# A change to a kernel

A Trainium2 kernel in raw Bass. Each change is traced through the code before it is run; then its result is given, and at the end why.

## The inputs

From the reference program:

~~~python
kernel_name = 'mk_decoder_postln_d2_seqx_r8_7a09f6'
~~~

The reference program's inputs, by name, type and shape:

~~~text
x: float32 [64, 64, 128]
ctx_1024: float32 [64, 64, 128]
mask_BxS2_bk0: bool [64, 64]
L0_attn_w_qkv: float32 [128, 384]
L0_attn_w_proj: float32 [128, 128]
L0_attn_b_proj: float32 [128]
L0_xattn_Wq: float32 [128, 128]
L0_xattn_Wk: float32 [128, 128]
L0_xattn_Wv: float32 [128, 128]
L0_xattn_Wo: float32 [128, 128]
L0_xattn_bo: float32 [128]
L0_ffn_fast_b: float32 [16, 16]
L0_ffn_w_fc: float32 [512, 128]
L0_ffn_w_proj: float32 [128, 512]
L0_ffn_u: float32 [512, 16]
L0_ffn_v: float32 [16, 128]
L0_ffn_gate: float32 []
L1_attn_Wq: float32 [128, 2048]
L1_attn_Wk: float32 [128, 2048]
L1_attn_Wv: float32 [128, 2048]
L1_attn_Wo: float32 [1024, 128]
L1_attn_lq1: float32 [64]
L1_attn_lk1: float32 [64]
L1_attn_lq2: float32 [64]
L1_attn_lk2: float32 [64]
L1_xattn_g1: float32 [128]
L1_xattn_b1: float32 [128]
L1_xattn_g2: float32 [128]
L1_xattn_b2: float32 [128]
L1_xattn_Wq: float32 [128, 1024]
L1_xattn_Wkv: float32 [128, 2048]
L1_xattn_Wout: float32 [1024, 128]
L1_ffn_router_w: float32 [128, 8]
L1_ffn_w1: float32 [8, 128, 512]
L1_ffn_b1: float32 [8, 512]
L1_ffn_w2: float32 [8, 512, 128]
L1_ffn_b2: float32 [8, 128]
~~~

## The kernel

This version passes the check below. Parts that the changes do not touch are left out, as marked.

~~~python
from contextlib import ExitStack
import concourse.bass as bass
from concourse import mybir
F32 = mybir.dt.float32
BF16 = mybir.dt.bfloat16
I32 = mybir.dt.int32
U8 = mybir.dt.uint8
U32 = mybir.dt.uint32
ALU = mybir.AluOpType
ACT = mybir.ActivationFunctionType
AX = mybir.AxisListType
P = 128
B, S, D = 64, 64, 128
NPAIR = B * S // P
# ... lines 15 to 18 left out
FF = 512
E, CAP = 8, 512
DUMP = E * CAP
REC = D + E + 1
VW = 2 * HD0 + 2
LAMBDA = 0.8
def wait(eng, sem, count):
    if not isinstance(count, int) or count > 0:
        eng.wait_ge(sem, count)
def bcast_rows(ap, rows=P):
    return bass.AP(ap.tensor, ap.offset, [[0, rows]] + list(ap.ap))
class Core:
    def __init__(self, nc, ctx):
        self.nc, self.ctx, self.sems = nc, ctx, {}
        self.psum = ctx.enter_context(nc.psum_tensor("bank", [P, 8, 512], F32))
        self.bank = [self.psum[:, n, :] for n in range(8)]
        self.ident = self.sb("ident", [P, P], F32)
# ... lines 36 to 38 left out
    def sb(self, name, shape, dt=F32, ctx=None):
        return (ctx or self.ctx).enter_context(self.nc.sbuf_tensor(name, shape, dt))
    def sem(self, name, ctx):
        handle = self.nc.alloc_semaphore(name)
        if ctx not in self.sems:
            self.sems[ctx] = []
            ctx.callback(self.give_back, ctx)
        self.sems[ctx].append(handle)
        return handle
# ... lines 48 to 91 left out
def low_head_phase(core, tag, x_in, kv_in, x_out, loads, transposed, causal, early):
    nc = core.nc
    cross = kv_in is not None
    with ExitStack() as ctx:
        def sb(name, shape, dt=F32):
            return core.sb(f"{tag}_{name}", shape, dt, ctx)
        def sem(name):
            return core.sem(f"{tag}_{name}", ctx)
# ... lines 100 to 124 left out
        ps_v, ps_x = ps_t[0], ps_t[1]
# ... lines 126 to 139 left out
        z_done, stats_done, mv_done, rstd_done, y_done = (sem("z_done"), sem("stats_done"), sem("mv_done"),
# ... lines 141 to 415 left out
    NT, R = FF // P, u.shape[1]
# ... lines 417 to 423 left out
def feed_forward_phase(core, x_in, x_out, loads):
    nc = core.nc
    NT = FF // P
# ... lines 427 to 429 left out
    R = low_rank.tile["fb"].shape[1]
    with ExitStack() as ctx:
        def sb(name, shape, dt=F32):
            return core.sb(f"ffn_{name}", shape, dt, ctx)
        def sem(name):
            return core.sem(f"ffn_{name}", ctx)
# ... lines 436 to 515 left out
        ps_x, ps_out = core.bank[0], core.bank[1]
# ... lines 517 to 519 left out
        xt_done, xT_ready, h_done, relu_done, sq_done, out_done = (sem("xt_done"), sem("xT_ready"), sem("h_done"),
                                                                   sem("relu_done"), sem("sq_done"), sem("out_done"))
        z_done, stats_done, mv_done, veps_done, rstd_done, y_done = (
            sem("z_done"), sem("stats_done"), sem("mv_done"), sem("veps_done"), sem("rstd_done"), sem("y_done"))
# ... lines 524 to 552 left out
        def _(pe):
            def slot(g, k, m, on):
# ... lines 555 to 560 left out
                if here(on, g, 0):
                    wait(pe, xT_ready, g + 1)
                    for t in range(NT):
                        wait(pe, relu_done, NT * (g - 1) + t + 1)
                        nc.tensor.matmul(ps_h[t][:, 0:GP * P], w_hidden[:, t * P:(t + 1) * P], xT[:, m % 2, :],
                                         start=True, stop=True).then_inc(h_done, 1)
                if here(on, g, -1):
                    wait(pe, sq_done, NT * g)
                    wait(pe, z_done, g - 1)
# ... lines 570 to 576 left out
        def _(act):
            def slot(g, k, m, on):
                if here(on, g, 1):
                    wait(act, xt_done, g + 2)
                    wait(act, h_done, NT * g)
                    nc.scalar.activation(xT[:, (m + 1) % 2, :], ps_x[:, 0:GP * P], ACT.Copy).then_inc(xT_ready, 1)
                if here(on, g, 0):
                    wait(act, sq_done, NT * (g - 1))
                    for t in range(NT):
                        wait(act, h_done, NT * g + t + 1)
# ... lines 587 to 589 left out
        def _(dve):
            def slot(g, k, m, on):
# ... lines 592 to 597 left out
                if here(on, g, -1):
                    o = (m + 1) % 2
                    wait(dve, out_done, g)
                    nc.vector.tensor_tensor(z[:, o, :, :], x[:, (m + 3) % 4, :, :],
                                            ps_out[:, 0:GP * P].rearrange("p (n d) -> p n d", n=GP), ALU.add)\
                        .then_inc(z_done, 1)
                    wait(dve, z_done, g)
# ... lines 605 to 631 left out
class EarlyWeights:
# ... lines 633 to 638 left out
    def start(self, eng):
        for n, w in enumerate(self.sources[:3]):
            eng.dma_start(self.raw[:, n, :, :].rearrange("p t d -> p (t d)"), w).then_inc(self.loaded[n], 16)
        eng.dma_start(self.wo[:, :, :], self.sources[3].rearrange("(t p) d -> p t d", p=P)).then_inc(self.wo_loaded, 16)
def head_product_weights(core, tag, pairs_of_heads, early, scores_first, w_score, w_vo):
    nc = core.nc
    NT = pairs_of_heads
    NQ = NT // 4
    with ExitStack() as own:
        def sb(name, shape):
            return core.sb(f"{tag}w_{name}", shape, F32, own)
        def sem(name):
            return core.sem(f"{tag}w_{name}", own)
# ... lines 652 to 658 left out
        def _(pe):
# ... lines 660 to 670 left out
            for m, (kind, q, par) in enumerate(prods):
                wait(pe, prod_copied, m - 3)
                rows = slice(par * HD1, (par + 1) * HD1)
# ... lines 674 to 691 left out
        def _(dve):
            for m, (kind, q, par) in enumerate(prods):
# ... lines 694 to 701 left out
                nc.vector.tensor_scalar(dst, src, by, None, ALU.mult).then_inc(prod_copied, 1)
def diff_weights(core, early, w_score, wv2, lam):
    nc = core.nc
    NT, NQ = H1, H1 // 4
    with ExitStack() as own:
        def sb(name, shape):
            return core.sb(f"diffw_{name}", shape, F32, own)
        def sem(name):
            return core.sem(f"diffw_{name}", own)
# ... lines 711 to 720 left out
        def _(sp):
            for n, v in enumerate(lam):
                sp.dma_start(lam_in[:, n, :], bcast_rows(v)).then_inc(lam_loaded, 16)
            sp.wait_ge(lam_loaded, 64)
        @block.tensor
        def _(pe):
# ... lines 727 to 734 left out
            for m in range(2 * NQ):
# ... lines 736 to 738 left out
                rows = slice(par * HD1, (par + 1) * HD1)
# ... lines 740 to 745 left out
        def _(act):
# ... lines 747 to 752 left out
            nc.scalar.activation(lam_exp[:, :], lam_dot[:, :], ACT.Exp).then_inc(lam_exp_done, 1)
        @block.vector
        def _(dve):
# ... lines 756 to 759 left out
            nc.vector.tensor_reduce(lam_dot[:, :], lam_prod[:, :, :], AX.X, ALU.add).then_inc(lam_dot_done, 1)
            for m in range(2 * NQ):
# ... lines 762 to 765 left out
                nc.vector.tensor_scalar(dst, src, float(HD1) ** -0.5, None, ALU.mult).then_inc(prod_copied, 1)
# ... lines 767 to 777 left out
def differential_attention_phase(core, x_in, x_out, cat_out, ctx_in, a, early):
# ... lines 779 to 783 left out
    with ExitStack() as ctx:
        def sb(name, shape, dt=F32):
            return core.sb(f"diff_{name}", shape, dt, ctx)
        def sem(name):
            return core.sem(f"diff_{name}", ctx)
# ... lines 789 to 819 left out
        z_done, y_done, lat_n_done, lat_g_done, lat_done = (sem("z_done"), sem("y_done"), sem("lat_n_done"),
# ... lines 821 to 839 left out
        def rows(t, i):
            return t[bass.ds(i, 1), :, :].rearrange("o p d -> p (o d)")
        @block.sync
        def _(sp):
            def store_cat(i, at, tile, sem_):
                for b in range(2):
                    sp.dma_start(cat_out[bass.ds(2 * i + b, 1), at:at + S, :].rearrange("o p d -> p (o d)"),
                                 tile[b * S:(b + 1) * S, :]).then_inc(sem_, 16)
# ... lines 848 to 853 left out
            def pair(i, par):
                if more(i):
                    sp.wait_ge(xt_done, i + 1)
                    sp.dma_start(x_t[:, :], rows(x_in, i + 1)).then_inc(x_loaded, 16)
                if have(i, 1):
                    wait(sp, z_done, i - 1)
                    sp.dma_start(x_res[:, :], rows(x_in, i - 1)).then_inc(res_loaded, 16)
                if have(i):
# ... lines 862 to 865 left out
                    if more(i):
                        sp.dma_start(ctx_t[:, :], rows(ctx_in, i + 1)).then_inc(ctx_loaded, 16)
                if have(i, 2):
                    sp.wait_ge(y_done, i - 1)
                    sp.dma_start(rows(x_out, i - 2), y[:, :]).then_inc(y_stored, 16)
# ... lines 871 to 873 left out
            sp.dma_start(x_t[:, :], rows(x_in, 0)).then_inc(x_loaded, 16)
            sp.dma_start(ctx_t[:, :], rows(ctx_in, 0)).then_inc(ctx_loaded, 16)
            for n, name in enumerate(("L1_xattn_g1", "L1_xattn_b1", "L1_xattn_g2", "L1_xattn_b2")):
                sp.dma_start(gb[:, n, :], bcast_rows(a[name])).then_inc(gb_loaded, 16)
            pairs(sp, pair)
            sp.wait_ge(y_stored, 16 * NPAIR)
            sp.wait_ge(lat_stored, 32 * NPAIR)
            sp.wait_ge(ctx_stored, 32 * NPAIR)
        @block.tensor
        def _(pe):
            def transpose_x(i):
                pe.wait_ge(x_loaded, 16 * (i + 1))
                wait(pe, k_copied, 8 * i)
                nc.tensor.transpose(ring[0][:, 0:P], x_t[:, :], core.ident[:, :]).then_inc(xt_done, 1)
# ... lines 888 to 977 left out
        def _(act):
# ... lines 979 to 988 left out
            def exps(n, d, part):
                act.wait_ge(sub_done, 2 * n + part + 1)
                cols = prob[:, d, LO:WIDE] if part == 0 else prob[:, d, 0:LO]
                nc.scalar.activation(cols, cols, ACT.Exp).then_inc(exp_done, 1)
# ... lines 993 to 1025 left out
        def _(dve):
# ... lines 1027 to 1048 left out
            def sums(n, d):
                dve.wait_ge(exp_done, 2 * n + 1)
                wait(dve, p_done, 2 * (n - 1))
                nc.vector.tensor_reduce(row_sum[:, d, 1, :],
                                        prob[:, d, LO:WIDE].rearrange("p (th h t) -> p h th t", th=2, h=HS),
                                        AX.XY, ALU.add).then_inc(sum_done, 1)
            def sums_low(n, d):
                dve.wait_ge(exp_done, 2 * n + 2)
                nc.vector.tensor_reduce(row_sum[:, d, 0, :], prob[:, d, 0:LO].rearrange("p (h t) -> p h t", h=HS),
                                        AX.X, ALU.add).then_inc(sum_done, 1)
                dve.wait_ge(sum_done, 2 * n + 2)
                nc.vector.reciprocal(inv_sum[:, d, :, :], row_sum[:, d, :, :]).then_inc(inv_done, 1)
            def pair(i, par):
                for d in range(2):
# ... lines 1063 to 1066 left out
                    if d == 0 and have(i, 2):
                        dve.wait_ge(res_loaded, 16 * (i - 1))
                        dve.wait_ge(wo_done, i - 1)
                        nc.vector.scalar_tensor_tensor(out=z[:, :], in0=ring[1][:, 0:D], scalar=1.0 - LAMBDA,
                                                       in1=x_res[:, :], op0=ALU.mult, op1=ALU.add).then_inc(z_done, 1)
                    if d == 1 and have(i, 2):
                        dve.wait_ge(rstd_done[0], i - 1)
                        wait(dve, y_stored, 16 * (i - 2))
                        nc.vector.tensor_scalar(y[:, :], z[:, :], mean_var[:, 0, 0:1], rstd[:, 0:1], ALU.subtract,
                                                ALU.mult).then_inc(y_done, 1)
# ... lines 1077 to 1087 left out
                    if d == 0:
                        if have(i, 2):
                            dve.wait_ge(z_done, i - 1)
# ... lines 1091 to 1098 left out
                    if d == 1:
# ... lines 1100 to 1104 left out
                        if have(i):
                            dve.wait_ge(rstd_done[2], i + 1)
                            wait(dve, ctx_stored, 32 * i)
                            nc.vector.tensor_scalar(ctx_n[:, :], ctx_t[:, :], mean_var[:, 2, 0:1], rstd[:, 2:3],
                                                    ALU.subtract, ALU.mult).then_inc(ctx_n_done, 1)
# ... lines 1110 to 1120 left out
                    if d == 1 and have(i, 2):
                        dve.wait_ge(rstd_done[1], i - 1)
                        wait(dve, lat_stored, 32 * (i - 2))
                        nc.vector.tensor_scalar(lat[:, :], y[:, :], mean_var[:, 1, 0:1], rstd[:, 1:2], ALU.subtract,
                                                ALU.mult).then_inc(lat_n_done, 1)
# ... lines 1126 to 1130 left out
        def _(pool):
# ... lines 1132 to 1135 left out
            def scale_shift(tile, m, normed, scaled, done, count):
                pool.wait_ge(normed, count)
                nc.gpsimd.tensor_tensor(tile[:, :], tile[:, :], gb[:, m, :], ALU.mult).then_inc(scaled, 1)
                pool.wait_ge(scaled, count)
                nc.gpsimd.tensor_tensor(tile[:, :], tile[:, :], gb[:, m + 1, :], ALU.add).then_inc(done, 1)
            def normalize(n, d):
                pool.wait_ge(inv_done, n + 1)
                nc.gpsimd.tensor_tensor(prob[:, d, 0:2 * LO].rearrange("p (g t) -> p g t", t=L),
                                        prob[:, d, 0:2 * LO].rearrange("p (g t) -> p g t", t=L),
                                        inv_sum[:, d, :, :].rearrange("p a h -> p (a h)")[:, :, None]
                                        .to_broadcast([P, 2 * HS, L]), ALU.mult).then_inc(p_done, 1)
# ... lines 1147 to 1169 left out
def latent_attention_phase(core, x_in, out_rows, cat, mask, a, early, route, xe):
    nc = core.nc
    NCH = 4 * NPAIR
    T = 2 * S
    L = S // 2
    with ExitStack() as ctx:
        def sb(name, shape, dt=F32):
            return core.sb(f"lat_{name}", shape, dt, ctx)
        def sem(name):
            return core.sem(f"lat_{name}", ctx)
        w_score, w_vo = sb("w_score", [P, H1, D]), sb("w_vo", [P, 2, H1 // 2, D])
        head_product_weights(core, "lat", H1 // 2, early, "q", w_score, w_vo)
        mask_sb, mask_bias = sb("mask", [P, B, S], U8), sb("mask_bias", [P, B, S], BF16)
        c_t, c_rep = sb("c_t", [P, 2, D]), sb("c_rep", [P, 2, 4, D])
        x_res = sb("x_res", [P, D])
        catT = sb("catT", [P, 2, 2, T])
        query = sb("query", [P, 2, 2, 4, S])
        prob = sb("prob", [P, 2, 4, T])
        probT = sb("probT", [P, 2, 4, 4, T])
        ctxT = sb("ctxT", [P, H1, 2, S])
        neg_max, row_sum, inv_sum = sb("neg_max", [P, 2, 4]), sb("row_sum", [P, 2, 4]), sb("inv_sum", [P, 2, 4])
        z, y = sb("z", [P, D]), sb("y", [P, D])
        stats, mean_var, rstd = sb("stats", [P, 6]), sb("mean_var", [P, 2]), sb("rstd", [P, 1])
        ps_g, ps_s, ps_x = core.bank[0], [core.bank[2], core.bank[3]], core.bank[1]
        ps_c = core.bank[4:8]
        ps_o = ps_c[0][:, 0:D]
        NB1 = E * FF // P
        b1_raw, router = sb("b1_raw", [NB1, P]), sb("router", [P, E])
        zeros = sb("zeros", [P, 8, REC])
# ... lines 1199 to 1215 stand in the diff
                                                                sem("rank_done"), sem("dest_done"))
        mask_loaded, mask_done = sem("mask_loaded"), sem("mask_done")
        ct_loaded, rep_loaded, res_loaded, out_stored = (sem("ct_loaded"), sem("rep_loaded"), sem("res_loaded"),
                                                         sem("out_stored"))
        yst_done, ymv_done, yveps_done, yrstd_done, yn_done, token_done = (
            sem("yst_done"), sem("ymv_done"), sem("yveps_done"), sem("yrstd_done"), sem("yn_done"), sem("token_done"))
# ... lines 1222 to 1224 left out
        inv_done, p_done, pT_done = sem("inv_done"), sem("p_done"), sem("pT_done")
        c_done, even_copied, odd_copied, o_done = (sem("c_done"), sem("even_copied"), sem("odd_copied"), sem("o_done"))
        z_done, st_done, mv_done, veps_done, rstd_done, y_done = (
            sem("z_done"), sem("st_done"), sem("mv_done"), sem("veps_done"), sem("rstd_done"), sem("y_done"))
        block = ctx.enter_context(nc.Block())
# ... lines 1230 to 1238 stand in the diff
                pair(i, i % 2)
        def rows(t, i):
            return t[bass.ds(i, 1), :, :].rearrange("o p d -> p (o d)")
        def evicted(r):
            return ctxT[:, :, :, :].rearrange("p (g e) b (f s) -> p e f b g s", e=2, f=2)[:, r // 2, r % 2, :, :, :]
        @block.sync
        def _(sp):
            def load_c(i):
                sp.dma_start(c_t[:, :, :], cat[bass.ds(2 * i, 2), :, :].rearrange("b t d -> t b d")).then_inc(ct_loaded, 16)
            def load_rep(i):
                src = cat[bass.ds(2 * i, 2), :, :].rearrange("b (tq p) d -> p (b tq) d", p=L)
# ... lines 1250 to 1252 left out
            def pair(i, par):
                if live(i) and live(i + 1):
                    sp.wait_ge(ct_done, i + 1)
                    load_c(i + 1)
                if live(i - 4):
                    sp.wait_ge(yn_done, i - 3)
                    sp.dma_start(out_rows[bass.ds(P * (i - 4), P), :], y_n[:, :]).then_inc(out_stored, 16)
                if live(i - 1):
                    wait(sp, c_done, i - 1)
                    load_rep(i - 1)
                if live(i - 2):
                    wait(sp, z_done, i - 2)
                    sp.dma_start(x_res[:, :], rows(x_in, i - 2)).then_inc(res_loaded, 16)
            sp.dma_start(mask_sb[:, :, :].rearrange("p b s -> p (b s)"), bcast_rows(mask.rearrange("b s -> (b s)")))\
                .then_inc(mask_loaded, 16)
            load_c(0)
            sp.dma_start(router[:, :], a["L1_ffn_router_w"]).then_inc(r_loaded, 16)
            sp.dma_start(b1_raw[:, :], a["L1_ffn_b1"].rearrange("e (t p) -> (e t) p", p=P)).then_inc(r_loaded, 16)
            sp.wait_ge(zeros_done, 1)
            for n in range(NZ):
# ... lines 1273 to 1281 stand in the diff
                pe.wait_ge(ct_loaded, 16 * (i + 1))
                wait(pe, catT_ready, i)
                for b in range(2):
                    last = nc.tensor.transpose(ps_x[:, b * T:(b + 1) * T], c_t[:, b, :], core.ident[:, :])
                last.then_inc(ct_done, 1)
            def queries(n, c, par):
                wait(pe, q_copied, n)
                for h in range(4):
                    last = nc.tensor.matmul(ps_g[:, h * P:(h + 1) * P].rearrange("p (b s) -> p b s", b=2),
                                            w_score[:, 4 * c + h, :], catT[:, par, :, S:T], start=True, stop=True)
# ... lines 1292 to 1307 left out
            def scores(n, i, c, par):
# ... lines 1309 to 1316 left out
                nc.tensor.matmul(ps[:, :].rearrange("p (b h t) -> p b h t", b=2, h=2)[:, :, :, 0:S], core.identb[:, :],
                                 mask_bias[:, bass.ds(2 * i, 2), None, :].to_broadcast([P, 2, 2, S]),
                                 start=False, stop=True).then_inc(s_done, 1)
            def pair(i, par):
                for c in range(4):
# ... lines 1322 to 1336 left out
                    if c == 2 and live(i - 1):
                        pe.wait_ge(rep_loaded, 64 * i)
                        pe.wait_ge(pT_done, 4 * i)
                        wait(pe, z_done, i - 1)
# ... lines 1341 to 1356 left out
                    if c == 0 and live(i - 3):
                        pe.wait_ge(y_done, i - 2)
                        nc.tensor.transpose(ps_x[:, 256:256 + P], y[:, :], core.ident[:, :]).then_inc(yt_done, 1)
            pe.wait_ge(r_loaded, 32)
            nc.tensor.transpose(ps_g[:, 0:NB1], b1_raw[:, :], core.ident[0:NB1, 0:NB1]).then_inc(b1_done, 1)
            transpose_cat(0)
            pe.wait_ge(b1_copied, 1)
            pe.wait_ge(r_const, 11)
# ... lines 1365 to 1367 left out
        def _(act):
# ... lines 1369 to 1373 left out
            def exps(n, q):
                act.wait_ge(max_done, n + 1)
                wait(act, pT_done, n - 1)
                for m in range(4):
                    last = nc.scalar.activation(prob[:, q, m, :], ps_s[q][:, m * T:(m + 1) * T], ACT.Exp,
                                                bias=neg_max[:, q, m:m + 1], accum_out=row_sum[:, q, m:m + 1])
                last.then_inc(exp_done, 1)
            def pair(i, par):
                for c in range(4):
                    n = 4 * i + c
                    if live(i):
# ... lines 1385 to 1389 left out
                    if live(i) if c > 0 else live(i - 1):
                        exps(n - 1, (c + 1) % 2)
                    if c == 3 and live(i) and live(i + 1):
                        copy_catT(i + 1, 1 - par)
                    if c == 3 and live(i - 1):
# ... lines 1395 to 1399 left out
                    if c == 0 and live(i - 3):
                        act.wait_ge(yt_done, i - 2)
                        wait(act, logits_done, i - 3)
                        nc.scalar.activation(yT[:, :], ps_x[:, 256:256 + P], ACT.Copy).then_inc(yT_ready, 1)
            act.wait_ge(b1_done, 1)
            nc.scalar.activation(route.b1T[:, :], ps_g[:, 0:NB1], ACT.Copy).then_inc(b1_copied, 1)
            copy_catT(0, 0)
            pairs(act, pair)
        @block.vector
        def _(dve):
# ... lines 1410 to 1419 stand in the diff
                steps(i, 3, nc.vector.tensor_scalar(sel[:, :], logits, top[:, :], 0.0, ALU.subtract, ALU.is_ge))
                steps(i, 4, nc.vector.tensor_tensor(sel[:, :], sel[:, :], order[:, :], ALU.mult))
                steps(i, 5, nc.vector.tensor_reduce(first[:, :], sel[:, :], AX.X, ALU.max))
                steps(i, 6, nc.vector.tensor_tensor(onehot[:, :], sel[:, :], first[:, :].to_broadcast([P, E]),
                                                    ALU.is_equal))
            def count_ranks(i):
# ... lines 1426 to 1433 stand in the diff
                wait(dve, dump_done, i - 3)
                steps(i, 12, nc.vector.scalar_tensor_tensor(out=place[:, :], in0=first[:, :], scalar=float(-CAP),
                                                            in1=place[:, :], op0=ALU.mult, op1=ALU.add))
                steps(i, 13, nc.vector.tensor_scalar(place[:, :], place[:, :], float(E * CAP - 1), dump[:, :],
# ... lines 1438 to 1444 stand in the diff
                    q = c % 2
                    if live(i) if c > 1 else live(i - 1):
                        dve.wait_ge(p_done, n - 1)
                        if c == 2:
# ... lines 1449 to 1452 left out
                    if live(i) if c > 0 else live(i - 1):
                        dve.wait_ge(exp_done, n)
                        nc.vector.reciprocal(inv_sum[:, 1 - q, :], row_sum[:, 1 - q, :]).then_inc(inv_done, 1)
                    if c == 1 and live(i - 2):
                        dve.wait_ge(res_loaded, 16 * (i - 1))
                        dve.wait_ge(o_done, i - 1)
                        nc.vector.tensor_tensor(z[:, :], x_res[:, :], ps_o, ALU.add).then_inc(z_done, 1)
                        dve.wait_ge(z_done, i - 1)
                        nc.vector.bn_stats(stats[:, :], z[:, :]).then_inc(st_done, 1)
                        dve.wait_ge(st_done, i - 1)
                    if c == 3 and live(i - 1):
# ... lines 1464 to 1468 left out
                    if c == 0 and live(i - 3):
# ... lines 1470 to 1472 left out
                    if live(i):
# ... lines 1474 to 1476 left out
                    if c == 0 and live(i - 3):
                        nc.vector.bn_aggr(y_mv[:, :], y_stats[:, :]).then_inc(ymv_done, 1)
                        dve.wait_ge(ymv_done, i - 2)
                        nc.vector.tensor_scalar(y_rstd[:, :], y_mv[:, 1:2], EPS, None, ALU.add).then_inc(yveps_done, 1)
                    if c == 2 and live(i - 3):
                        dve.wait_ge(yrstd_done, i - 2)
                        wait(dve, out_stored, 16 * (i - 3))
                        nc.vector.tensor_scalar(y_n[:, :], y[:, :], y_mv[:, 0:1], y_rstd[:, :], ALU.subtract, ALU.mult)\
                            .then_inc(yn_done, 1)
                    if c == 1 and live(i - 2):
                        nc.vector.bn_aggr(mean_var[:, :], stats[:, :]).then_inc(mv_done, 1)
# ... lines 1488 to 1501 stand in the diff
            nc.vector.memset(zeros[:, :, :], 0.0).then_inc(zeros_done, 1)
            dve.wait_ge(r_const, 8)
            nc.vector.tensor_copy(order[:, :], order_i[:, :]).then_inc(r_const, 1)
            nc.vector.tensor_copy(dump[:, :], dump_i[:, :]).then_inc(r_const, 1)
            nc.vector.tensor_copy(token[:, :], token_i[:, :]).then_inc(r_const, 1)
            dve.wait_ge(r_const, 11)
            dve.wait_ge(mask_loaded, 16)
            nc.vector.tensor_scalar(mask_bias[:, :, :], mask_sb[:, :, :], -NEG, NEG, ALU.mult, ALU.add).then_inc(mask_done, 1)
# ... lines 1510 to 1524 stand in the diff
                    if c == 2 and live(i - 2):
                        pool.wait_ge(veps_done, i - 1)
                        nc.gpsimd.tensor_tensor(rstd[:, :], rstd[:, :], core.eps_pow[:, :], ALU.pow).then_inc(rstd_done, 1)
                    if live(i) if c > 0 else live(i - 1):
                        q = (c + 1) % 2
                        pool.wait_ge(inv_done, n)
                        nc.gpsimd.tensor_tensor(prob[:, q, :, :], prob[:, q, :, :],
                                                inv_sum[:, q, :, None].to_broadcast([P, 4, T]), ALU.mult)\
                            .then_inc(p_done, 1)
                    if c == 1 and live(i - 3):
                        pool.wait_ge(yveps_done, i - 2)
# ... lines 1536 to 1542 stand in the diff
            nc.gpsimd.iota(dump_i[:, :], pattern=[[P, 1]], base=DUMP, channel_multiplier=1).then_inc(r_const, 1)
            pool.wait_ge(r_const, 6)
            nc.gpsimd.iota(token_i[:, :], pattern=[[P, 1]], base=B * S, channel_multiplier=-1).then_inc(r_const, 1)
            pool.wait_ge(r_const, 7)
            nc.gpsimd.affine_select(out=tri[:, :], in_=tri[:, :], compare_op=ALU.is_ge, fill=0.0, base=0,
                                    pattern=[[1, P]], channel_multiplier=-1).then_inc(r_const, 1)
            pool.wait_ge(r_const, 11)
            pool.wait_ge(zeroed, 16 * NZ)
# ... lines 1551 to 1557 stand in the diff
    with ExitStack() as ctx:
        def sb(name, shape, dt=F32):
# ... lines 1560 to 1568 stand in the diff
        place = sb("place", [P, E, NR], U32)
        base, z, y = sb("base", [P, 2, NR, D]), sb("z", [P, 2, NR, D]), sb("y", [P, 2, NR, D])
# ... lines 1571 to 1579 stand in the diff
                                                                   sem("place_done"), sem("base_done"))
        z_done, stats_done, mv_done, veps_done, rstd_done, y_done = (
            sem("z_done"), sem("stats_done"), sem("mv_done"), sem("veps_done"), sem("rstd_done"), sem("y_done"))
        scattered = [sem(f"scattered{p}") for p in range(2)]
# ... lines 1584 to 1606 stand in the diff
                if e < E:
                    pe.wait_ge(rT_ready, e + 1)
                    pe.wait_ge(w1_loaded[e % 2], 16 * (e // 2 + 1))
                    for t in range(NT):
                        wait(pe, relu_done, NT * (e - 1) + t + 1)
                        nc.tensor.matmul(ps_h[t][:, :], w1[:, e % 2, t * P:(t + 1) * P], rT[:, e % 2, :],
                                         start=True, stop=True).then_inc(h_done, 1)
                if e + 1 < E:
                    transpose_rows(e + 1)
                if e > 0:
                    pe.wait_ge(relu_done, NT * e)
                    pe.wait_ge(w2_loaded[(e - 1) % 2], 32 * ((e - 1) // 2 + 1))
                    for r in range(NR):
                        wait(pe, z_done, NR * (e - 1) + r - 1)
                        for t in range(NT):
                            last = nc.tensor.matmul(ps_out[r % 2][:, 0:D], hidden[:, (e - 1) % 2, t, r * P:(r + 1) * P],
                                                    w2[:, (e - 1) % 2, t, :], start=(t == 0), stop=(t == NT - 1))
                        last.then_inc(out_done, 1)
        @block.scalar
        def _(act):
            def take_rows(e):
# ... lines 1628 to 1635 stand in the diff
                for t in range(NT):
                    act.wait_ge(h_done, NT * e + t + 1)
                    nc.scalar.activation(hidden[:, e % 2, t, :], ps_h[t][:, :], ACT.Relu,
                                         bias=route.b1T[:, NT * e + t:NT * e + t + 1]).then_inc(relu_done, 1)
                if e + 1 < E:
                    take_rows(e + 1)
        @block.vector
        def _(dve):
# ... lines 1644 to 1650 stand in the diff
                dve.wait_ge(gate_done, e + 1)
# ... lines 1652 to 1658 stand in the diff
                nc.vector.bn_stats(stats[:, e % 2, r, :], z[:, e % 2, r, :]).then_inc(stats_done, 1)
            def variances(e, half):
                for r in (2 * half, 2 * half + 1):
                    dve.wait_ge(stats_done, NR * e + r + 1)
                    nc.vector.bn_aggr(mean_var[:, e % 2, r, :], stats[:, e % 2, r, :]).then_inc(mv_done, 1)
                dve.wait_ge(mv_done, NR * e + 2 * half + 2)
                nc.vector.tensor_scalar(rstd[:, e % 2, 2 * half:2 * half + 2], mean_var[:, e % 2, 2 * half:2 * half + 2, 1],
                                        EPS, None, ALU.add).then_inc(veps_done, 1)
            def finish(e):
                dve.wait_ge(base_done, NR * (e + 1))
                for r in range(NR):
                    dve.wait_ge(out_done, NR * e + r + 1)
                    nc.vector.scalar_tensor_tensor(out=z[:, e % 2, r, :], in0=ps_out[r % 2][:, 0:D],
                                                   scalar=gate[:, e, r:r + 1], in1=base[:, e % 2, r, :],
                                                   op0=ALU.mult, op1=ALU.add).then_inc(z_done, 1)
# ... lines 1674 to 1677 left out
                statistics(e, NR - 1)
                variances(e, 1)
                wait(dve, scattered[e % 2], 16 * NR * (e // 2))
                for r in range(NR):
                    dve.wait_ge(rstd_done, 2 * e + r // 2 + 1)
                    nc.vector.tensor_scalar(y[:, e % 2, r, :], z[:, e % 2, r, :], mean_var[:, e % 2, r, 0:1],
                                            rstd[:, e % 2, r:r + 1], ALU.subtract, ALU.mult).then_inc(y_done, 1)
            for e in range(E + 1):
                if e < E:
# ... lines 1687 to 1690 left out
        def _(pool):
            for e in range(E):
# ... lines 1693 to 1698 left out
                for r in range(NR):
                    pool.wait_ge(y_done, NR * e + r + 1)
                    pool.indirect_dma_start(out=out_rows, out_offset=bass.IndirectOffsetOnAxis(ap=place[:, e, r:r + 1], axis=0),
                                            in_=y[:, e % 2, r, :], in_offset=None, bounds_check=B * S - 1,
                                            oob_is_err=False).then_inc(scattered[e % 2], 16)
            for p in range(2):
                pool.wait_ge(scattered[p], 16 * NR * (E // 2))
def decoder(nc, a, out):
# ... lines 1707 to 1709 left out
    with ExitStack() as ctx:
        core = Core(nc, ctx)
# ... lines 1712 to 1730 left out
        xe = nc.dram_tensor("expert_rows", (DUMP + B * S, REC), F32, kind="Internal").ap()
        out_rows = out.rearrange("b s d -> (b s) d")
        route = Routing(core, ctx)
# ... lines 1734 to 1758 left out
~~~

## The check

Each version is built for the chip and then run in the instruction-level simulator with its race detector on. The run must end, and the outputs must be finite and agree with the reference within bounds. A version can fail by a data race, a semaphore race, a deadlock, NaN or inf, wrong values, a read of memory that it has not written, or a refusal by the build. The simulator fills memory that was never written with NaN and refuses most reads of bytes that still belong to an earlier tile. The race detector takes semaphore waits and drains, with what follows from them, as order. Queue order serves between TensorE's matmuls and transposes, except in the row-tile case below; on another engine it does not order a compute instruction's write after an earlier compute instruction's read, whatever the distance. It also counts as data races, when nothing orders them, two engines on one PSUM bank and 32-partition quadrant, reads included; two matmuls from different row tiles of one tiling mode into one bank and quadrant; and two Pool instructions in which different Q7 cores both read or both write the same 16 partitions, the cores being counted from each operand's start partition. A wait on an engine's compute instruction covers its earlier compute instructions. Most reads of SBUF or PSUM bytes last written under another tensor's name are refused, padding included.

## Change 1, to the kernel above

~~~diff
--- before.py
+++ after.py
@@ -1199,17 +1199,17 @@
         tri, ones = sb("tri", [P, P], BF16), sb("ones", [P, P], BF16)
         order_i, order = sb("order_i", [P, E], I32), sb("order", [P, E])
         dump_i, dump, dump_step = sb("dump_i", [P, 1], I32), sb("dump", [P, 1]), sb("dump_step", [P, 1])
-        y_s, yT = sb("y_s", [P, REC]), sb("yT", [P, P])
+        y_s, yT = sb("y_s", [P, 2, REC]), sb("yT", [P, P])
         token_i, token, y_n = sb("token_i", [P, 1], I32), sb("token", [P, 1]), sb("y_n", [P, D])
         y_stats, y_mv, y_rstd = sb("y_stats", [P, 6]), sb("y_mv", [P, 2]), sb("y_rstd", [P, 1])
         top, first, place, valid = sb("top", [P, 1]), sb("first", [P, 1]), sb("place", [P, 1]), sb("valid", [P, 1])
         sel, rank, base = sb("sel", [P, E]), sb("rank", [P, E]), sb("base", [P, E])
         onehot = sb("onehot", [P, E], BF16)
-        dest = sb("dest", [P, 1], U32)
+        dest = sb("dest", [P, 2], U32)
         NZ = DUMP // (8 * P)
         STEPS = 14
-        r_loaded, r_const, zeros_done, zeroed, scattered = (sem("r_loaded"), sem("r_const"), sem("zeros_done"),
-                                                            sem("zeroed"), sem("scattered"))
+        r_loaded, r_const, zeros_done, zeroed = sem("r_loaded"), sem("r_const"), sem("zeros_done"), sem("zeroed")
+        scattered = [sem(f"scattered{p}") for p in range(2)]
         b1_done, b1_copied = sem("b1_done"), sem("b1_copied")
         step_done, dump_done, rows_ready = sem("step_done"), sem("dump_done"), sem("rows_ready")
         yt_done, yT_ready, logits_done, rank_done, dest_done = (sem("yt_done"), sem("yT_ready"), sem("logits_done"),
@@ -1230,9 +1230,9 @@
         def live(i):
             return not isinstance(i, int) or 0 <= i < NPAIR
         def pairs(eng, pair):
-            for i in range(4):
+            for i in range(6):
                 pair(i, i % 2)
-            with eng.Fori(2, NPAIR // 2 - 1) as k:
+            with eng.Fori(3, NPAIR // 2 - 1) as k:
                 pair(2 * k, 0)
                 pair(2 * k + 1, 1)
             for i in range(NPAIR - 2, NPAIR + 4):
@@ -1273,9 +1273,13 @@
                 sp.dma_start(xe[n * 8 * P:(n + 1) * 8 * P, :].rearrange("(r p) d -> p r d", p=P), zeros[:, :, :])\
                     .then_inc(zeroed, 16)
             pairs(sp, pair)
+            for e in range(2):
+                route.load_w1(sp, a, e)
+                route.load_w2(sp, a, e)
             sp.wait_ge(out_stored, 16 * NPAIR)
             sp.wait_ge(zeroed, 16 * NZ)
-            sp.wait_ge(scattered, 16 * NPAIR)
+            for par in range(2):
+                sp.wait_ge(scattered[par], 16 * (NPAIR // 2))
         @block.tensor
         def _(pe):
             def transpose_cat(i):
@@ -1410,10 +1414,10 @@
             def steps(i, at, ins):
                 ins.then_inc(step_done, 1)
                 dve.wait_ge(step_done, STEPS * (i - 3) + at)
-            def choose_expert(i):
+            def choose_expert(i, par):
                 logits = ps_x[:, 384:384 + E]
-                diff = y_s[:, D:D + E]
-                wait(dve, scattered, 16 * (i - 3))
+                diff = y_s[:, 1 - par, D:D + E]
+                wait(dve, scattered[1 - par], 8 * (i - 4 + par))
                 dve.wait_ge(logits_done, i - 2)
                 steps(i, 1, nc.vector.tensor_reduce(top[:, :], logits, AX.X, ALU.max))
                 steps(i, 2, nc.vector.tensor_scalar(diff, logits, top[:, :], None, ALU.subtract))
@@ -1426,8 +1430,9 @@
                 dve.wait_ge(rank_done, i - 2)
                 steps(i, 7, nc.vector.tensor_tensor(rank[:, :], base[:, :], ps_x[:, 400:400 + E], ALU.add))
                 steps(i, 8, nc.vector.tensor_tensor(base[:, :], base[:, :], ps_x[:, 416:416 + E], ALU.add))
-            def choose_row(i):
-                nc.vector.tensor_copy(y_s[:, 0:D], y[:, :]).then_inc(rows_ready, 1)
+            def keep_tokens(par):
+                nc.vector.tensor_copy(y_s[:, 1 - par, 0:D], y[:, :]).then_inc(rows_ready, 1)
+            def choose_row(i, par):
                 steps(i, 9, nc.vector.tensor_tensor(rank[:, :], rank[:, :], onehot[:, :], ALU.mult))
                 steps(i, 10, nc.vector.tensor_reduce(place[:, :], rank[:, :], AX.X, ALU.add))
                 steps(i, 11, nc.vector.tensor_scalar(valid[:, :], place[:, :], float(CAP), None, ALU.is_le))
@@ -1438,7 +1443,7 @@
                                                      ALU.add, ALU.subtract))
                 steps(i, 14, nc.vector.tensor_scalar(place[:, :], place[:, :], valid[:, :], dump[:, :],
                                                      ALU.mult, ALU.add))
-                nc.vector.tensor_copy(dest[:, :], place[:, :]).then_inc(dest_done, 1)
+                nc.vector.tensor_copy(dest[:, 1 - par:2 - par], place[:, :]).then_inc(dest_done, 1)
             def pair(i, par):
                 for c in range(4):
                     n = 4 * i + c
@@ -1488,14 +1493,17 @@
                         dve.wait_ge(mv_done, i - 1)
                         nc.vector.tensor_scalar(rstd[:, :], mean_var[:, 1:2], EPS, None, ALU.add).then_inc(veps_done, 1)
                     if c == 1 and live(i - 3):
-                        choose_expert(i)
+                        choose_expert(i, par)
                     if c == 3 and live(i - 3):
+                        keep_tokens(par)
                         count_ranks(i)
-                        choose_row(i)
                     if c == 3 and live(i - 2):
                         dve.wait_ge(rstd_done, i - 1)
+                        wait(dve, rows_ready, i - 2)
                         nc.vector.tensor_scalar(y[:, :], z[:, :], mean_var[:, 0:1], rstd[:, :], ALU.subtract, ALU.mult)\
                             .then_inc(y_done, 1)
+                    if c == 3 and live(i - 3):
+                        choose_row(i, par)
             for tile in (tri, ones, base):
                 nc.vector.memset(tile[:, :], 0.0 if tile is base else 1.0).then_inc(r_const, 1)
             nc.vector.memset(dump_step[:, :], float(P)).then_inc(r_const, 1)
@@ -1510,15 +1518,15 @@
             pairs(dve, pair)
         @block.gpsimd
         def _(pool):
-            def scatter(i):
+            def scatter(i, par):
                 pool.wait_ge(rows_ready, i - 2)
                 pool.wait_ge(dest_done, i - 2)
                 nc.gpsimd.tensor_tensor(dump[:, :], dump[:, :], dump_step[:, :], ALU.add).then_inc(dump_done, 1)
-                nc.gpsimd.tensor_copy(y_s[:, D + E:REC], token[:, :]).then_inc(token_done, 1)
+                nc.gpsimd.tensor_copy(y_s[:, 1 - par, D + E:REC], token[:, :]).then_inc(token_done, 1)
                 pool.wait_ge(token_done, 2 * (i - 3) + 1)
                 nc.gpsimd.tensor_tensor(token[:, :], token[:, :], dump_step[:, :], ALU.subtract).then_inc(token_done, 1)
-                pool.indirect_dma_start(out=xe, out_offset=bass.IndirectOffsetOnAxis(ap=dest[:, 0:1], axis=0),
-                                        in_=y_s[:, :], in_offset=None).then_inc(scattered, 16)
+                pool.indirect_dma_start(out=xe, out_offset=bass.IndirectOffsetOnAxis(ap=dest[:, 1 - par:2 - par], axis=0),
+                                        in_=y_s[:, 1 - par, :], in_offset=None).then_inc(scattered[1 - par], 16)
             def pair(i, par):
                 for c in range(4):
                     n = 4 * i + c
@@ -1536,7 +1544,7 @@
                         nc.gpsimd.tensor_tensor(y_rstd[:, :], y_rstd[:, :], core.eps_pow[:, :], ALU.pow)\
                             .then_inc(yrstd_done, 1)
                     if c == 3 and live(i - 3):
-                        scatter(i)
+                        scatter(i, par)
             pool.wait_ge(r_const, 4)
             nc.gpsimd.iota(order_i[:, :], pattern=[[-1, E]], base=E, channel_multiplier=0).then_inc(r_const, 1)
             pool.wait_ge(r_const, 5)
@@ -1551,7 +1559,18 @@
             pairs(pool, pair)
 class Routing:
     def __init__(self, core, ctx):
-        self.b1T = core.sb("route_b1T", [P, E * FF // P], F32, ctx)
+        NT = FF // P
+        self.b1T = core.sb("route_b1T", [P, E * NT], F32, ctx)
+        self.w1, self.w2 = core.sb("exp_w1", [P, 2, FF], F32, ctx), core.sb("exp_w2", [P, 2, NT, D], F32, ctx)
+        self.b2 = core.sb("exp_b2", [P, 2, D], F32, ctx)
+        self.w1_loaded = [core.sem(f"exp_w1_loaded{p}", ctx) for p in range(2)]
+        self.w2_loaded = [core.sem(f"exp_w2_loaded{p}", ctx) for p in range(2)]
+    def load_w1(self, sp, a, e):
+        sp.dma_start(self.w1[:, e % 2, :], a["L1_ffn_w1"][e, :, :]).then_inc(self.w1_loaded[e % 2], 16)
+    def load_w2(self, sp, a, e):
+        sp.dma_start(self.w2[:, e % 2, :, :], a["L1_ffn_w2"][e, :, :].rearrange("(t p) d -> p t d", p=P))\
+            .then_inc(self.w2_loaded[e % 2], 16)
+        sp.dma_start(self.b2[:, e % 2, :], bcast_rows(a["L1_ffn_b2"][e, :])).then_inc(self.w2_loaded[e % 2], 16)
 def moe_phase(core, out_rows, xe, a, route):
     nc = core.nc
     NT, NR = FF // P, CAP // P
@@ -1560,9 +1579,8 @@
             return core.sb(f"exp_{name}", shape, dt, ctx)
         def sem(name):
             return core.sem(f"exp_{name}", ctx)
-        rows = sb("rows", [P, 3, NR, REC])
-        w1, w2 = sb("w1", [P, 2, FF]), sb("w2", [P, 2, NT, D])
-        b2 = sb("b2", [P, 2, D])
+        rows = sb("rows", [P, 4, NR, REC])
+        w1, w2, b2 = route.w1, route.w2, route.b2
         rT = sb("rT", [P, 2, CAP])
         hidden = sb("hidden", [P, 2, NT, CAP])
         expo, total, gate = sb("expo", [P, E, NR, E]), sb("total", [P, E, NR]), sb("gate", [P, E, NR])
@@ -1571,9 +1589,8 @@
         stats, mean_var, rstd = sb("stats", [P, 2, NR, 6]), sb("mean_var", [P, 2, NR, 2]), sb("rstd", [P, 2, NR])
         ps_x, ps_out = core.bank[0], [core.bank[1], core.bank[6]]
         ps_h = [core.bank[2], core.bank[3], core.bank[4], core.bank[5]]
-        rows_loaded = [sem(f"rows_loaded{p}") for p in range(3)]
-        w1_loaded = [sem(f"w1_loaded{p}") for p in range(2)]
-        w2_loaded = [sem(f"w2_loaded{p}") for p in range(2)]
+        rows_loaded = [sem(f"rows_loaded{p}") for p in range(4)]
+        w1_loaded, w2_loaded = route.w1_loaded, route.w2_loaded
         rt_done, rT_ready, h_done, relu_done, out_done = (sem("rt_done"), sem("rT_ready"), sem("h_done"),
                                                           sem("relu_done"), sem("out_done"))
         expo_done, total_done, gate_done, place_done, base_done = (sem("expo_done"), sem("total_done"), sem("gate_done"),
@@ -1584,23 +1601,25 @@
         block = ctx.enter_context(nc.Block())
         @block.sync
         def _(sp):
-            for e in range(E):
-                wait(sp, z_done, NR * (e - 2))
-                sp.dma_start(rows[:, e % 3, :, :], xe[e * CAP:(e + 1) * CAP, :].rearrange("(r p) w -> p r w", p=P))\
-                    .then_inc(rows_loaded[e % 3], 16)
-                wait(sp, h_done, NT * (e - 1))
-                sp.dma_start(w1[:, e % 2, :], a["L1_ffn_w1"][e, :, :]).then_inc(w1_loaded[e % 2], 16)
-                wait(sp, z_done, NR * (e - 1))
-                sp.dma_start(w2[:, e % 2, :, :], a["L1_ffn_w2"][e, :, :].rearrange("(t p) d -> p t d", p=P))\
-                    .then_inc(w2_loaded[e % 2], 16)
-                sp.dma_start(b2[:, e % 2, :], bcast_rows(a["L1_ffn_b2"][e, :])).then_inc(w2_loaded[e % 2], 16)
+            def load_rows(e):
+                wait(sp, z_done, NR * (e - 3))
+                sp.dma_start(rows[:, e % 4, :, :], xe[e * CAP:(e + 1) * CAP, :].rearrange("(r p) w -> p r w", p=P))\
+                    .then_inc(rows_loaded[e % 4], 16)
+            load_rows(0)
+            load_rows(1)
+            for e in range(2, E):
+                sp.wait_ge(h_done, NT * (e - 1))
+                route.load_w1(sp, a, e)
+                load_rows(e)
+                sp.wait_ge(z_done, NR * (e - 1))
+                route.load_w2(sp, a, e)
         @block.tensor
         def _(pe):
             def transpose_rows(e):
-                pe.wait_ge(rows_loaded[e % 3], 16 * (e // 3 + 1))
+                pe.wait_ge(rows_loaded[e % 4], 16 * (e // 4 + 1))
                 wait(pe, rT_ready, e)
                 for r in range(NR):
-                    last = nc.tensor.transpose(ps_x[:, r * P:(r + 1) * P], rows[:, e % 3, r, 0:D], core.ident[:, :])
+                    last = nc.tensor.transpose(ps_x[:, r * P:(r + 1) * P], rows[:, e % 4, r, 0:D], core.ident[:, :])
                 last.then_inc(rt_done, 1)
             transpose_rows(0)
             for e in range(E + 1):
@@ -1628,8 +1647,8 @@
                 act.wait_ge(rt_done, e + 1)
                 wait(act, h_done, NT * (e - 1))
                 nc.scalar.activation(rT[:, e % 2, :], ps_x[:, :], ACT.Copy).then_inc(rT_ready, 1)
-                act.wait_ge(rows_loaded[e % 3], 16 * (e // 3 + 1))
-                nc.scalar.activation(expo[:, e, :, :], rows[:, e % 3, :, D:D + E], ACT.Exp).then_inc(expo_done, 1)
+                act.wait_ge(rows_loaded[e % 4], 16 * (e // 4 + 1))
+                nc.scalar.activation(expo[:, e, :, :], rows[:, e % 4, :, D:D + E], ACT.Exp).then_inc(expo_done, 1)
             take_rows(0)
             for e in range(E):
                 wait(act, out_done, NR * (e - 1))
@@ -1644,7 +1663,7 @@
             def prepare(e):
                 dve.wait_ge(expo_done, e + 1)
                 nc.vector.tensor_reduce(total[:, e, :], expo[:, e, :, :], AX.X, ALU.add).then_inc(total_done, 1)
-                nc.vector.tensor_scalar(place[:, e, :], rows[:, e % 3, :, D + E], -1.0, float(B * S), ALU.mult, ALU.add)\
+                nc.vector.tensor_scalar(place[:, e, :], rows[:, e % 4, :, D + E], -1.0, float(B * S), ALU.mult, ALU.add)\
                     .then_inc(place_done, 1)
                 dve.wait_ge(total_done, e + 1)
                 nc.vector.reciprocal(gate[:, e, :], total[:, e, :]).then_inc(gate_done, 1)
@@ -1652,7 +1671,7 @@
                 dve.wait_ge(w2_loaded[e % 2], 32 * (e // 2 + 1))
                 for r in range(NR):
                     nc.vector.scalar_tensor_tensor(out=base[:, e % 2, r, :], in0=b2[:, e % 2, :], scalar=gate[:, e, r:r + 1],
-                                                   in1=rows[:, e % 3, r, 0:D], op0=ALU.mult, op1=ALU.add)\
+                                                   in1=rows[:, e % 4, r, 0:D], op0=ALU.mult, op1=ALU.add)\
                         .then_inc(base_done, 1)
             def statistics(e, r):
                 dve.wait_ge(z_done, NR * e + r + 1)
~~~

### Trace

1. Hunks in order.
   - `y_s` becomes [P, 2, REC] and `dest` becomes [P, 2]. `scattered` becomes a list of two semaphores.
   - `pairs` peels 6 pairs and `Fori` starts at 3.
   - SP loads w1/w2/b2 for experts 0 and 1 at the end of the latent phase, and its final wait is split by parity.
   - `choose_expert(i, par)` uses slot 1-par and a new threshold. `keep_tokens` is split out of `choose_row`, and `dest` is written at column 1-par.
   - At c == 3 the DVE order becomes `keep_tokens`, `count_ranks`, y write, `choose_row`; the y write gains a `rows_ready` wait.
   - Pool `scatter` uses slot 1-par.
   - `Routing` owns w1, w2, b2 and their four semaphores.
   - In `moe_phase`, `rows` goes from 3 to 4 slots, and the SP order changes.

2. Loop coverage. NPAIR = 64*64/128 = 32. The peel gives i = 0..5, `Fori(3, 15)` gives k = 3..14, hence i = 6..29, and the tail gives 30..35. Nothing is skipped or repeated. Every guard treated as true in the loop holds: i-4 is at least 2, and i+1 is at most 30. The parity passed is i%2 throughout.

3. Scatter threshold. Row group j = i-3 lives in slot j%2 = 1-par. Earlier scatters in that slot number (j-(1-par))/2, so the count needed is 8*(i-4+par).
   - i=3, par=1: 0, skipped. i=4, par=0: 0, skipped.
   - i=5: 16, meaning scatter 0. i=6: 8*2 = 16 on slot 1, meaning scatter 1 (j=3 follows j=1).
   - i=29, par=1: 208 = 13*16; j=26 follows 13 even ones. i=34, par=0: 240 = 15*16; j=31 follows 15 odd ones.

   The formula is exact. SP's final count is 16*16 = 256 per slot, and each slot gets 16 scatters.

4. Can two scatters on one semaphore be in flight, which the Trainium skill (DMA page, 16 increments) warns against? Scatter j is issued after `pool.wait_ge(rows_ready, i - 2)`. DVE raises that in `keep_tokens`, behind its wait for scatter j-2. One DMA is in flight per semaphore, so every wait value has one meaning.

5. Bytes of `y_s` slot b. Columns 0:128 come from `keep_tokens`, 128:136 from step 2's `diff`, and 136:137 from Pool's token copy. REC = 137, so all are written before the DMA. DVE's two writes follow the scattered wait directly. Pool's token write follows `rows_ready`, and so inherits it. The DMA itself is issued after `rows_ready`, `dest_done` and `token_done >= 2*(i-3)+1`. Reuse and first read are both covered.

6. `dest`: par=0 gives column 1:2, par=1 gives 0:1, in both writer and reader. The writer is past the wait for the previous scatter of that column. The [P,1] slice is a legal offset operand, as `place[:, e, r:r + 1]` is in the MoE scatter.

7. Two scatters may now write `xe` together. Could they hit one row? Places are expert*CAP + rank - 1 with a running `base`, hence distinct across groups. Overflow goes to DUMP + p + 128*j, with dump advanced once per group, also distinct. Rows below DUMP were zeroed, and Pool waits `zeroed` 16*NZ beforehand. No bytes are shared. The MoE code also issues consecutive scatters to distinct rows without waits, so the target is evidently not treated there as one region.

8. Removing DVE's wait for scatter j-1 could expose Pool's own chain. `dump` for step 12 onward is still guarded by `wait(dve, dump_done, i - 3)`. `token` is written by the subtract of j-1 and read by the copy of j. Between them Pool runs the `y_rstd` power at c == 1, live for every scattering pair. DVE waits `yrstd_done, i - 2` at c == 2, then issues `keep_tokens`, and Pool waits on that. A wait on the power covers the earlier subtract, so even i=33 and i=34, where the p_done traffic has ended, keep the order.

9. The y write now precedes `choose_row`. Its earlier readers are the y statistics, the PE transpose, `y_n` and `keep_tokens`. After `keep_tokens` at pair i, `rows_ready` is i-2, exactly the new wait: i=2 skips, i=3 needs 1, i=33 needs 31. That wait covers DVE's earlier reads. PE's read is covered by `logits_done`/`rank_done`, which follow `yT_ready` and so `yt_done`. `keep_tokens` reads a finished y, since PE's `y_done` wait reaches DVE through `logits_done`.

10. Does moving y ahead of steps 9-14 break step numbering or a PSUM claim? `step_done` still runs 1..14 in the same order, because `rows_ready` and `y_done` are separate. The `ps_x` reads are steps 1, 2, 7 and 8, all still before y. PE's next yt transpose waits `y_done`, so it still follows step 8. `rows_ready` no longer implies step 8; any use of it in omitted PE/ACT lines cannot be seen. The printed user is Pool, which cannot touch PSUM.

11. Liveness at c == 3. DVE waits `rstd_done, i - 1` before `choose_row(i)`. Pool produces it at c == 2, ahead of scatter(i), which waits `dest_done`. DVE's `dump_done, i-3` needs only scatter(i-1). No cycle.

12. Early weight loads. `route` holds w1, w2 and b2 in the outer context, so no later phase reuses those bytes. The semaphores start at 0 and also belong to the outer context. MoE waits 16 on w1 and 32 on w2 for e = 0, 1, matching the one and two DMAs. The added space is 4096+4096+1024 = 9216 bytes during other phases; the full total cannot be formed. The names `exp_w1`, `exp_w2` and `exp_b2` no longer appear in `moe_phase`. `give_back` is left out.

13. MoE SP order. Iteration e waits `h_done` 4*(e-1), loads w1(e), loads rows(e) after `z_done` 4*(e-3), then waits `z_done` 4*(e-1) for w2.
   - e=2: h(0) needs rows(0) and w1(0), both issued. rows(2) goes out before the wait for z(0), which PE reaches only after h(1) and `transpose_rows(2)`.
   - e=4: slot 0 is refilled after z_done 4, when expert 0 has left its rows.
   - e=7: w1 waits 24, i.e. h(5); rows(7) waits z 16, i.e. z(3); w2 waits 24, i.e. z(5). PE needs rows(7) before out(5), and it is already issued.

   DVE's base(e) needs w2(e), which needs only z(e-2), its earlier work. No cycle.

14. Row-slot readers. PE and ACT wait `rows_loaded[e % 4] >= 16*(e//4+1)`: e=3 gives 16, e=4 gives 32 on slot 0. DVE reads behind `expo_done`. z(e-4) follows base, gate, exponentials and hidden matmuls of e-4, so the refill is safe. All `% 3` uses printed have become `% 4`.

15. Weighing. No printed line yields a fault. The riskiest new access is DVE and Pool refilling a `y_s` slot while the other slot's scatter flies. It is closed by `wait(dve, scattered[1 - par], 8 * (i - 4 + par))`, carried to Pool by `rows_ready`. Residual risk lies in omitted lines: `give_back`, the total space, and unseen uses of `rows_ready`. The forecast is a pass.

Verdict before the run: it passes the check (chance of passing: 88 in 100).

### Result

The version passed the check.

## Why change 1 passed

A near version failed with a data race:

~~~text
RaceCondition: Single-core race (core 0)
WRITE(lat_dest) without proper synchronization with prior op READ(lat_dest) that updates lat_scattered0 to 16, but this WRITE only waited on lat_scattered0 >= 0 since its last clear or decrement (1153 increments before that are not counted).
Prior Instruction I-12095 :  PL DMACopy out=[dt.float32@expert_rows_set:[[137, 8192], [1, 137]]] in=[dt.float32@lat_y_s_set:[[274, 128], [1, 137]], dt.uint32@lat_dest_set:[[1, 128], [1, 1]], R[Pool_last_index_12093]] queue=qPoolDynamic mode=Copy oob_is_err=True cce_op=AluOpType.bypass single_packet=False ant_dge_precooked=False  update:S[lat_scattered0]+=16
[cut]
~~~

From that version to this one:

~~~diff
--- before.py
+++ after.py
@@ -1206,5 +1206,5 @@
         sel, rank, base = sb("sel", [P, E]), sb("rank", [P, E]), sb("base", [P, E])
         onehot = sb("onehot", [P, E], BF16)
-        dest = sb("dest", [P, 1], U32)
+        dest = sb("dest", [P, 2], U32)
         NZ = DUMP // (8 * P)
         STEPS = 14
@@ -1433,5 +1433,5 @@
             def keep_tokens(par):
                 nc.vector.tensor_copy(y_s[:, 1 - par, 0:D], y[:, :]).then_inc(rows_ready, 1)
-            def choose_row(i):
+            def choose_row(i, par):
                 steps(i, 9, nc.vector.tensor_tensor(rank[:, :], rank[:, :], onehot[:, :], ALU.mult))
                 steps(i, 10, nc.vector.tensor_reduce(place[:, :], rank[:, :], AX.X, ALU.add))
@@ -1444,5 +1444,5 @@
                 steps(i, 14, nc.vector.tensor_scalar(place[:, :], place[:, :], valid[:, :], dump[:, :],
                                                      ALU.mult, ALU.add))
-                nc.vector.tensor_copy(dest[:, :], place[:, :]).then_inc(dest_done, 1)
+                nc.vector.tensor_copy(dest[:, 1 - par:2 - par], place[:, :]).then_inc(dest_done, 1)
             def pair(i, par):
                 for c in range(4):
@@ -1504,5 +1504,5 @@
                             .then_inc(y_done, 1)
                     if c == 3 and live(i - 3):
-                        choose_row(i)
+                        choose_row(i, par)
             for tile in (tri, ones, base):
                 nc.vector.memset(tile[:, :], 0.0 if tile is base else 1.0).then_inc(r_const, 1)
@@ -1526,5 +1526,5 @@
                 pool.wait_ge(token_done, 2 * (i - 3) + 1)
                 nc.gpsimd.tensor_tensor(token[:, :], token[:, :], dump_step[:, :], ALU.subtract).then_inc(token_done, 1)
-                pool.indirect_dma_start(out=xe, out_offset=bass.IndirectOffsetOnAxis(ap=dest[:, 0:1], axis=0),
+                pool.indirect_dma_start(out=xe, out_offset=bass.IndirectOffsetOnAxis(ap=dest[:, 1 - par:2 - par], axis=0),
                                         in_=y_s[:, 1 - par, :], in_offset=None).then_inc(scattered[1 - par], 16)
             def pair(i, par):
~~~

The easiest thing to break was `dest`. Before the change, `wait(dve, scattered, 16 * (i - 3))` held DVE until every earlier scatter had finished, so one column was enough. The new `wait(dve, scattered[1 - par], 8 * (i - 4 + par))` counts only the scatters of its own slot. Group j = i - 3 waits for group j - 2, while scatter j - 1 may still be reading its offsets.

The near version already had that wait and two `y_s` slots, but one `dest` column. Its message names a DMA that reads `lat_dest` and `lat_y_s` and raises `lat_scattered0` to 16. That is group 0, issued at i = 3. The unordered write is the `dest` copy at i = 4, the only printed write of `dest` between that scatter and DVE's first wait on `scattered[0]`, at i = 5. There 1 - par is 1 and the count is 8 * 0 = 0, so the helper emits no wait, and nothing had waited on `lat_scattered0`.

In the passing version `dest[:, 1 - par:2 - par]` gives group 1 column 1, while scatter 0 reads column 0. Column 0 is next written at i = 5, behind `scattered[0]` >= 16. Writer and Pool reader use the same slice.

The rule, that only the full 16 means that all of a DMA's data has landed, comes from the skill's DMA page. The race detector asks for that count here before the offset column that the DMA reads is rewritten, as the message shows.

On a chip. No chip run of this version is shown, and a pass in the simulator leaves that open.

The trace in hindsight. The forecast was right. Step 6, with the counts of step 3, decided it. Those counts recompute: 0, 0, 16, 16, 208 and 240.

Step 10 is false in "The `ps_x` reads are steps 1, 2, 7 and 8": step 3 also reads `logits`, so they are 1, 2, 3, 7 and 8, all before the y write. It is also false in "The printed user is Pool": DVE itself waits on `rows_ready` before the y write, as step 9 says. That does no harm, because DVE has already waited for step 8 through `step_done`.

Step 7 is false in "issues consecutive scatters to distinct rows without waits": each has `pool.wait_ge(y_done, ...)`; what is absent between them is a wait on a scatter. Its "evidently" was a guess about the checker.

The pass settles for this check the doubts over overlapping scatters into `xe`, the space total of step 12, the unseen `give_back`, and the left-out uses of `rows_ready` in step 10.

To carry over. When one completion semaphore is split by parity so that two DMAs may be in flight, check that every operand that the DMA reads and the kernel rewrites, the offset column as well as the data tile, has a slot per parity or a wait of its own. The wait for the previous DMA is gone for all of them.
